# A change to a kernel

A Trainium2 kernel in raw Bass. Each change is traced through the code before it is run; then its result is given, and at the end why.

## The inputs

From the reference program:

~~~python
kernel_name = 'mk_conv_preact_d1_conv_nchw192_ee3bb5'
~~~

The reference program's inputs, by name, type and shape:

~~~text
x: float32 [8, 192, 128, 128]
L0_conv_Wi: float32 [64, 192]
L0_conv_bi: float32 [64]
L0_conv_W_ih: float32 [192, 64]
L0_conv_W_hh: float32 [192, 64]
L0_conv_b_ih: float32 [192]
L0_conv_b_hh: float32 [192]
L0_conv_Wo: float32 [192, 64]
L0_conv_bo: float32 [192]
~~~

## The kernel

This version passes the check below.

~~~python
import concourse.bass as bass
from concourse import mybir
from contextlib import ExitStack
def gru_scan_2d_kernel(nc: bass.Bass, x, wi_t, bi, w_ih_t, w_hh_t, b_ih, b_hh, wo_t, bo,
                       avg_part, sel_low, sel_high_a, sel_high_b, out):
    fp32 = mybir.dt.float32
    ALU = mybir.AluOpType
    ACT = mybir.ActivationFunctionType
    B, C, HH, WW = x.shape
    D = wi_t.shape[1]
    P = 128
    GROUPS = 32
    EPS = 1e-5
    PX = HH * WW
    PAIRS = B // 2
    T = WW
    N = HH
    N2 = 2 * N
    TILE = 512
    TILES = PX // TILE
    XSLOTS = 4
    OSLOTS = 2
    CLOW = P
    CHIGH = C - CLOW
    SPART = C * PX // P
    CHUNK = 768
    CPI = SPART // CHUNK
    BNF = CHUNK // 2
    NSTAT = 2 * CPI
    UN = 4
    N_WEIGHT_LOADS = 6 + 2 * (5 + 3 * 4)
    assert CPI * UN == T and CHIGH == D == 64 and HH == WW == P
    x_px = x.rearrange("b c h w -> b c (h w)")
    out_px = out.rearrange("b c h w -> b c (h w)")
    x_flat = x.rearrange("b c h w -> b (c h w)").rearrange("b (p m) -> b p m", p=P)
    ctx = ExitStack()
    with ctx:
        def sb(name, shape, dt=fp32):
            return ctx.enter_context(nc.sbuf_tensor(name, shape, dt))
        def sem(name):
            return ctx.enter_context(nc.semaphore(name))
        seq = sb("seq", [P, PX])
        hsum = sb("hsum", [P, PX])
        xt = sb("xt", [P, XSLOTS, 3, TILE])
        ot = sb("ot", [P, OSLOTS, 3, TILE])
        sx = sb("sx", [P, 2, CHUNK])
        bn = sb("bn", [P, 2, NSTAT * 6])
        h = sb("h", [P, 2, 2, N2])
        r = sb("r", [P, 2, N2])
        z = sb("z", [P, 2, N2])
        t1 = sb("t1", [P, 2, N2])
        t2 = sb("t2", [P, 2, N2])
        n = sb("n", [P, 2, N2])
        d = sb("d", [P, 2, N2])
        e = sb("e", [P, 2, N2])
        wi_low = sb("wi_low", [P, D])
        wi_high = sb("wi_high", [P, P])
        wa = sb("wa", [P, D])
        wb = sb("wb", [P, D])
        wc = sb("wc", [P, P])
        wx = sb("wx", [P, 3, P])
        wh = sb("wh", [P, 3, P])
        wo_a = sb("wo_a", [P, P])
        wo_b = sb("wo_b", [P, P])
        wo_c = sb("wo_c", [P, P])
        s_avg = sb("s_avg", [P, P])
        s_low = sb("s_low", [P, P])
        s_ha = sb("s_ha", [P, P])
        s_hb = sb("s_hb", [P, P])
        bih = sb("bih", [P, 3])
        bhh = sb("bhh", [P, 3])
        brz = sb("brz", [P, 2])
        bi2 = sb("bi2", [P, 1])
        bo_low = sb("bo_low", [P, 1])
        bo_high = sb("bo_high", [P, 1])
        mv = sb("mv", [P, 2, 2])
        sm = sb("sm", [P, 12, 3])
        bseq = sb("bseq", [P, 1])
        spare = sb("spare", [P, 16])
        bank = [ctx.enter_context(nc.psum_tensor(f"bank{i}", [P, TILE], fp32)) for i in range(8)]
        rx_ps = [bank[0], bank[3]]
        hn_ps = [bank[1], bank[4]]
        z_ps = [bank[2], bank[5]]
        fin_ps = [bank[0:3], bank[3:6]]
        proj_ps = bank[6:8]
        stat_ps = bank[6]
        w_loaded = sem("w_loaded")
        w_zeroed = sem("w_zeroed")
        w_ready = sem("w_ready")
        x_loaded = [sem(f"x_loaded{i}") for i in range(XSLOTS)]
        x_finished = sem("x_finished")
        out_stored = [sem(f"out_stored{i}") for i in range(OSLOTS)]
        sx_loaded = [sem(f"sx_loaded{i}") for i in range(2)]
        sx_used = [sem(f"sx_used{i}") for i in range(2)]
        stat_dve = sem("stat_dve")
        stat_pe = sem("stat_pe")
        stat_sd = sem("stat_sd")
        seq_ready = sem("seq_ready")
        proj_ready = sem("proj_ready")
        fin_ready = sem("fin_ready")
        pre_r = [sem(f"pre_r{c}") for c in range(2)]
        pre_n = [sem(f"pre_n{c}") for c in range(2)]
        pre_z = [sem(f"pre_z{c}") for c in range(2)]
        r_ready = [sem(f"r_ready{c}") for c in range(2)]
        z_ready = [sem(f"z_ready{c}") for c in range(2)]
        t1_ready = [sem(f"t1_ready{c}") for c in range(2)]
        t2_ready = [sem(f"t2_ready{c}") for c in range(2)]
        n_ready = [sem(f"n_ready{c}") for c in range(2)]
        d_ready = [sem(f"d_ready{c}") for c in range(2)]
        e_ready = [sem(f"e_ready{c}") for c in range(2)]
        h_ready = [sem(f"h_ready{c}") for c in range(2)]
        h_added = [sem(f"h_added{c}") for c in range(2)]
        hsum_zeroed = sem("hsum_zeroed")
        H1 = T + 1
        NSD = 17
        NSP = 3
        seq_hw = seq[:, :].rearrange("p (h w) -> p h w", w=WW)
        hsum_hw = hsum[:, :].rearrange("p (h w) -> p h w", w=WW)
        def pixels(view, c, back, t):
            s = (T - 1) - t if back else t
            if c == 0:
                return view[:, :, bass.ds(s, 1)].rearrange("p h w -> p (h w)")
            return view[:, bass.ds(s, 1), :].rearrange("p h w -> p (h w)")
        block = ctx.enter_context(nc.Block())
        @block.sync
        def _(sp):
            loads = [(wi_low[:, :], wi_t[0:CLOW, :]), (s_avg[:, :], avg_part), (s_low[:, :], sel_low),
                     (s_ha[:, :], sel_high_a), (s_hb[:, :], sel_high_b)]
            bo_col = bo.rearrange("(c o) -> c o", o=1)
            bi_col = bi.rearrange("(c o) -> c o", o=1)
            loads.append((bo_low[:, :], bo_col[0:CLOW, :]))
            sp.wait_ge(w_zeroed, 1)
            for k in range(2):
                half = slice(k * D, (k + 1) * D)
                loads += [(wi_high[half, half], wi_t[CLOW:C, :]),
                          (wo_c[half, half], wo_t[:, CLOW:C]),
                          ((wo_a, wo_b)[k][half, :], wo_t[:, 0:CLOW]),
                          (bi2[half, :], bi_col),
                          (bo_high[half, :], bo_col[CLOW:C, :])]
                for g in range(3):
                    loads += [(wx[half, g, half], w_ih_t[:, g * D:(g + 1) * D]),
                              (wh[half, g, half], w_hh_t[:, g * D:(g + 1) * D]),
                              (bih[half, g:g + 1], b_ih.rearrange("(c o) -> c o", o=1)[g * D:(g + 1) * D, :]),
                              (bhh[half, g:g + 1], b_hh.rearrange("(c o) -> c o", o=1)[g * D:(g + 1) * D, :])]
            assert len(loads) == N_WEIGHT_LOADS
            for dst, src in loads:
                sp.dma_start(dst, src).then_inc(w_loaded, 16)
            def load_stats(pair):
                with sp.Fori(0, CPI) as i:
                    for a in range(2):
                        sp.wait_ge(sx_used[a], 1 + CPI * pair + i)
                        src = x_flat[bass.ds(2 * pair + a, 1), :, bass.ds(i * CHUNK, CHUNK)]
                        sp.dma_start(sx[:, a, :], src.rearrange("b p m -> (b p) m")).then_inc(sx_loaded[a], 16)
            def load_x(pair, i, s):
                img = 2 * pair
                px = bass.ds((i + s) * TILE, TILE)
                def src(k, lo, hi):
                    return x_px[bass.ds(img + k, 1), lo:hi, px].rearrange("b c n -> (b c) n")
                sp.dma_start(xt[:, s, 0, :], src(0, 0, CLOW)).then_inc(x_loaded[s], 16)
                sp.dma_start(xt[:, s, 1, :], src(1, 0, CLOW)).then_inc(x_loaded[s], 16)
                sp.dma_start(xt[0:D, s, 2, :], src(0, CLOW, C)).then_inc(x_loaded[s], 16)
                sp.dma_start(xt[D:P, s, 2, :], src(1, CLOW, C)).then_inc(x_loaded[s], 16)
            def pair_loads(g, stats):
                for s in range(XSLOTS):
                    sp.wait_ge(x_finished, TILES * g + s + 1)
                    load_x(g, 0, s)
                with sp.Fori(1, TILES // XSLOTS) as j:
                    i = j * XSLOTS
                    for s in range(XSLOTS):
                        sp.wait_ge(proj_ready, TILES * g + i + s - XSLOTS + 1)
                        load_x(g, i, s)
                if stats:
                    load_stats(g + 1)
                for s in range(XSLOTS):
                    sp.wait_ge(proj_ready, TILES * g + TILES - XSLOTS + s + 1)
                    load_x(g, 0, s)
                with sp.Fori(1, TILES // XSLOTS) as j:
                    i = j * XSLOTS
                    for s in range(XSLOTS):
                        sp.wait_ge(x_finished, TILES * g + i + s + 1)
                        load_x(g, i, s)
            load_stats(0)
            with sp.Fori(0, PAIRS - 1) as g:
                pair_loads(g, True)
            pair_loads(PAIRS - 1, False)
        @block.gpsimd
        def _(pool):
            for w in (wi_high, wo_a, wo_b, wo_c, wx):
                pool.memset(w[:], 0.0)
            pool.memset(wh[:], 0.0).then_inc(w_zeroed, 1)
            with pool.Fori(0, PAIRS) as g:
                with pool.Fori(0, T // 2) as j:
                    t0 = j * 2
                    pool.wait_ge(hsum_zeroed, g + 1)
                    for u in range(2):
                        for c in range(2):
                            pool.wait_ge(h_ready[c], H1 * g + t0 + u + 2)
                            pool.wait_ge(h_added[1 - c], 1 + T * g + t0 + u + c)
                            for back in range(2):
                                px = pixels(hsum_hw, c, back, t0 + u)
                                ins = pool.tensor_tensor(px, px, h[:, c, (u + 1) % 2, back * N:(back + 1) * N],
                                                         ALU.add)
                            ins.then_inc(h_added[c], 1)
        @block.scalar
        def _(act):
            with act.Fori(0, PAIRS) as g:
                act.wait_ge(stat_dve, NSD * g + 6)
                act.activation(sm[:, 1, :], sm[:, 0, :], ACT.Sqrt).then_inc(stat_sd, 1)
                act.wait_ge(stat_dve, NSD * g + NSD)
                with act.Fori(0, TILES // 2) as j:
                    i = j * 2
                    for s in range(2):
                        act.wait_ge(proj_ready, TILES * g + i + s + 1)
                        act.activation(seq[:, bass.ds((i + s) * TILE, TILE)], proj_ps[s][:, :], ACT.Identity,
                                       bias=bseq[:, 0:1]).then_inc(seq_ready, 1)
                with act.Fori(0, T) as t:
                    for c in range(2):
                        act.wait_ge(pre_r[c], T * g + t + 1)
                        act.activation(r[:, c, :], rx_ps[c][:, 0:N2], ACT.Sigmoid, bias=brz[:, 0:1])\
                           .then_inc(r_ready[c], 1)
                        act.wait_ge(pre_z[c], T * g + t + 1)
                        act.activation(z[:, c, :], z_ps[c][:, 0:N2], ACT.Sigmoid, bias=brz[:, 1:2])\
                           .then_inc(z_ready[c], 1)
                        act.wait_ge(t2_ready[c], 1 + T * g + t + 1)
                        act.activation(n[:, c, :], t2[:, c, :], ACT.Tanh, bias=bih[:, 2:3])\
                           .then_inc(n_ready[c], 1)
                def store(i, s):
                    act.wait_ge(x_finished, XSLOTS + TILES * g + i + s + 1)
                    px = bass.ds((i + s) * TILE, TILE)
                    def dst(k, lo, hi):
                        return out_px[bass.ds(2 * g + k, 1), lo:hi, px].rearrange("b c n -> (b c) n")
                    act.dma_start(dst(0, 0, CLOW), ot[:, s, 0, :]).then_inc(out_stored[s], 16)
                    act.dma_start(dst(1, 0, CLOW), ot[:, s, 1, :]).then_inc(out_stored[s], 16)
                    act.dma_start(dst(0, CLOW, C), ot[0:D, s, 2, :]).then_inc(out_stored[s], 16)
                    act.dma_start(dst(1, CLOW, C), ot[D:P, s, 2, :]).then_inc(out_stored[s], 16)
                with act.Fori(0, TILES // OSLOTS) as j:
                    i = j * OSLOTS
                    for s in range(OSLOTS):
                        store(i, s)
            for s in range(OSLOTS):
                act.wait_ge(out_stored[s], 64 * (PAIRS * TILES // OSLOTS + 1))
        @block.tensor
        def _(pe):
            pe.wait_ge(w_loaded, 16 * N_WEIGHT_LOADS)
            pe.wait_ge(w_ready, 4)
            with pe.Fori(0, PAIRS) as g:
                pe.wait_ge(stat_dve, NSD * g + 2)
                pe.matmul(stat_ps[:, 0:2], s_avg[:, :], mv[:, :, 0], start=True, stop=True).then_inc(stat_pe, 1)
                pe.wait_ge(stat_dve, NSD * g + 5)
                pe.matmul(stat_ps[:, 8:10], s_low[:, :], mv[:, 0, :], start=True, stop=True)
                pe.matmul(stat_ps[:, 10:12], s_low[:, :], mv[:, 1, :], start=True, stop=True)
                pe.matmul(stat_ps[:, 12:14], s_ha[:, :], mv[:, 0, :], start=True, stop=False)
                pe.matmul(stat_ps[:, 12:14], s_hb[:, :], mv[:, 1, :], start=False, stop=True).then_inc(stat_pe, 1)
                pe.wait_ge(stat_dve, NSD * g + 13)
                pe.matmul(stat_ps[:, 16:17], wi_high[:, :], sm[:, 8, 2:3], start=True, stop=False,
                          skip_group_check=True)
                pe.matmul(stat_ps[0:D, 16:17], wi_low[:, :], sm[:, 8, 0:1], start=False, stop=True,
                          skip_group_check=True)
                pe.matmul(stat_ps[D:P, 16:17], wi_low[:, :], sm[:, 8, 1:2], start=False, stop=True,
                          skip_group_check=True).then_inc(stat_pe, 1)
                with pe.Fori(0, TILES // XSLOTS) as j:
                    i = j * XSLOTS
                    pe.wait_ge(stat_dve, NSD * g + NSD)
                    pe.wait_ge(x_finished, XSLOTS + TILES * g)
                    for s in range(XSLOTS):
                        pe.wait_ge(x_loaded[s], 64 * (2 * (TILES // XSLOTS) * g + 1) + 16 * i)
                        pe.wait_ge(seq_ready, TILES * g + i + s + 1)
                        ps = proj_ps[s % 2]
                        pe.matmul(ps[:, :], wc[:, :], xt[:, s, 2, :], start=True, stop=False, skip_group_check=True)
                        pe.matmul(ps[0:D, :], wa[:, :], xt[:, s, 0, :], start=False, stop=True,
                                  skip_group_check=True)
                        pe.matmul(ps[D:P, :], wb[:, :], xt[:, s, 1, :], start=False, stop=True,
                                  skip_group_check=True).then_inc(proj_ready, 1)
                with pe.Fori(0, T // 2) as j:
                    t0 = j * 2
                    pe.wait_ge(seq_ready, 2 + TILES * (g + 1))
                    for u in range(2):
                        t = t0 + u
                        for c in range(2):
                            rx, hn, zz = rx_ps[c], hn_ps[c], z_ps[c]
                            def x_part(ps, col, gate, start):
                                for back in range(2):
                                    pe.matmul(ps[:, col + back * N:col + (back + 1) * N], wx[:, gate, :],
                                              pixels(seq_hw, c, back, t), start=start and back == 0, stop=False,
                                              skip_group_check=True)
                            pe.wait_ge(z_ready[c], 1 + T * g + t)
                            x_part(zz, 0, 1, True)
                            pe.wait_ge(t2_ready[c], 1 + T * g + t)
                            x_part(rx, 0, 0, True)
                            x_part(rx, N2, 2, False)
                            pe.wait_ge(h_ready[c], H1 * g + t + 1)
                            hc = h[:, c, u, :]
                            pe.matmul(rx[:, 0:N2], wh[:, 0, :], hc, start=False, stop=True,
                                      skip_group_check=True).then_inc(pre_r[c], 1)
                            pe.matmul(hn[:, 0:N2], wh[:, 2, :], hc, start=True, stop=True,
                                      skip_group_check=True).then_inc(pre_n[c], 1)
                            pe.matmul(zz[:, 0:N2], wh[:, 1, :], hc, start=False, stop=True,
                                      skip_group_check=True).then_inc(pre_z[c], 1)
                with pe.Fori(0, TILES // 2) as j:
                    i = j * 2
                    for c in range(2):
                        pe.wait_ge(h_added[c], 1 + T * (g + 1))
                    for s in range(2):
                        pe.wait_ge(x_finished, XSLOTS - 1 + TILES * g + i + s)
                        hs = hsum[:, bass.ds((i + s) * TILE, TILE)]
                        pe.matmul(fin_ps[s][0][:, :], wo_a[:, :], hs, start=True, stop=True)
                        pe.matmul(fin_ps[s][1][:, :], wo_b[:, :], hs, start=True, stop=True)
                        pe.matmul(fin_ps[s][2][:, :], wo_c[:, :], hs, start=True, stop=True).then_inc(fin_ready, 1)
        @block.vector
        def _(dve):
            tokens = [(x_finished, XSLOTS), (seq_ready, 2), (fin_ready, 1)] + [(o, 64) for o in out_stored]
            for c in range(2):
                tokens += [(s, 1) for s in (h_added[c], z_ready[c], t2_ready[c], sx_used[c])]
            for k, (token, count) in enumerate(tokens):
                dve.memset(spare[:, k:k + 1], 0.0).then_inc(token, count)
            dve.wait_ge(w_loaded, 16 * N_WEIGHT_LOADS)
            dve.tensor_tensor(brz[:, :], bih[:, 0:2], bhh[:, 0:2], ALU.add).then_inc(w_ready, 1)
            dve.tensor_scalar(wo_a[:, :], wo_a[:, :], 0.25, None, ALU.mult).then_inc(w_ready, 1)
            dve.tensor_scalar(wo_b[:, :], wo_b[:, :], 0.25, None, ALU.mult).then_inc(w_ready, 1)
            dve.tensor_scalar(wo_c[:, :], wo_c[:, :], 0.25, None, ALU.mult).then_inc(w_ready, 1)
            def chunk_stats(pair, i, a):
                dve.wait_ge(sx_loaded[a], 16 * (CPI * pair + i + 1))
                for k in range(2):
                    ins = dve.bn_stats(bn[:, a, :].rearrange("p (s k) -> p s k", k=12)[:, bass.ds(i, 1), 6 * k:6 * k + 6]
                                       .rearrange("p s k -> p (s k)"), sx[:, a, k * BNF:(k + 1) * BNF])
                ins.then_inc(sx_used[a], 1)
            def scan(g, stats):
                with dve.Fori(0, T // UN) as i:
                    for u in range(UN):
                        t = UN * i + u
                        for c in range(2):
                            old, new = h[:, c, u % 2, :], h[:, c, (u + 1) % 2, :]
                            k = T * g + t + 1
                            dve.wait_ge(pre_n[c], k)
                            dve.wait_ge(r_ready[c], k)
                            dve.scalar_tensor_tensor(out=t1[:, c, :], in0=hn_ps[c][:, 0:N2],
                                                     scalar=bhh[:, 2:3], in1=r[:, c, :], op0=ALU.add,
                                                     op1=ALU.mult).then_inc(t1_ready[c], 1)
                            dve.wait_ge(t1_ready[c], k)
                            dve.tensor_tensor(t2[:, c, :], rx_ps[c][:, N2:2 * N2], t1[:, c, :], ALU.add)\
                               .then_inc(t2_ready[c], 1)
                            if stats and u == 1:
                                chunk_stats(g + 1, i, c)
                            dve.wait_ge(n_ready[c], k)
                            dve.tensor_tensor(d[:, c, :], old, n[:, c, :], ALU.subtract).then_inc(d_ready[c], 1)
                            dve.wait_ge(z_ready[c], k + 1)
                            dve.wait_ge(d_ready[c], k)
                            dve.tensor_tensor(e[:, c, :], z[:, c, :], d[:, c, :], ALU.mult).then_inc(e_ready[c], 1)
                            dve.wait_ge(e_ready[c], k)
                            dve.wait_ge(h_added[c], T * g + t)
                            dve.tensor_tensor(new, n[:, c, :], e[:, c, :], ALU.add).then_inc(h_ready[c], 1)
            def stat_chain(g):
                base = NSD * g
                def done(k):
                    dve.wait_ge(stat_dve, base + k)
                for c in range(2):
                    dve.wait_ge(h_added[c], 1 + T * g)
                    dve.wait_ge(sx_used[c], 1 + CPI * (g + 1))
                    dve.memset(h[:, c, 0, :], 0.0).then_inc(h_ready[c], 1)
                for a in range(2):
                    dve.bn_aggr(mv[:, a, :], bn[:, a, :]).then_inc(stat_dve, 1)
                done(2)
                dve.wait_ge(stat_pe, NSP * g + 1)
                dve.tensor_tensor(sm[:, 2, 0:2], mv[:, :, 0], stat_ps[:, 0:2], ALU.subtract).then_inc(stat_dve, 1)
                done(3)
                dve.tensor_tensor(sm[:, 3, 0:2], sm[:, 2, 0:2], sm[:, 2, 0:2], ALU.mult).then_inc(stat_dve, 1)
                done(4)
                dve.tensor_tensor(mv[:, :, 1], mv[:, :, 1], sm[:, 3, 0:2], ALU.add).then_inc(stat_dve, 1)
                dve.wait_ge(stat_pe, NSP * g + 2)
                chan = stat_ps[:, 8:14].rearrange("p (i k) -> p i k", k=2)
                dve.tensor_scalar(sm[:, 0, :], chan[:, :, 1], EPS, None, ALU.add).then_inc(stat_dve, 1)
                dve.tensor_copy(sm[:, 4, :], chan[:, :, 0]).then_inc(stat_dve, 1)
                dve.wait_ge(stat_sd, g + 1)
                dve.reciprocal(sm[:, 5, :], sm[:, 1, :]).then_inc(stat_dve, 1)
                done(8)
                dve.tensor_tensor(sm[:, 6, :], sm[:, 5, :], sm[:, 5, :], ALU.mult).then_inc(stat_dve, 1)
                done(9)
                dve.tensor_tensor(sm[:, 7, :], sm[:, 6, :], sm[:, 0, :], ALU.mult).then_inc(stat_dve, 1)
                done(10)
                dve.tensor_scalar(sm[:, 10, :], sm[:, 7, :], -0.5, 1.5, ALU.mult, ALU.add).then_inc(stat_dve, 1)
                done(11)
                dve.tensor_tensor(sm[:, 11, :], sm[:, 5, :], sm[:, 10, :], ALU.mult).then_inc(stat_dve, 1)
                done(12)
                dve.scalar_tensor_tensor(out=sm[:, 8, :], in0=sm[:, 4, :], scalar=-1.0, in1=sm[:, 11, :],
                                         op0=ALU.mult, op1=ALU.mult).then_inc(stat_dve, 1)
                dve.tensor_scalar(wa[:, :], wi_low[:, :], sm[:, 11, 0:1], None, ALU.mult).then_inc(stat_dve, 1)
                dve.tensor_scalar(wb[:, :], wi_low[:, :], sm[:, 11, 1:2], None, ALU.mult).then_inc(stat_dve, 1)
                dve.tensor_scalar(wc[:, :], wi_high[:, :], sm[:, 11, 2:3], None, ALU.mult).then_inc(stat_dve, 1)
                dve.wait_ge(stat_pe, NSP * g + 3)
                dve.tensor_tensor(bseq[:, :], stat_ps[:, 16:17], bi2[:, :], ALU.add).then_inc(stat_dve, 1)
                dve.wait_ge(fin_ready, 1 + TILES * g)
                dve.memset(hsum[:, :], 0.0).then_inc(hsum_zeroed, 1)
            def finish(g):
                with dve.Fori(0, TILES // XSLOTS) as j:
                    i = j * XSLOTS
                    for s in range(XSLOTS):
                        o = s % OSLOTS
                        dve.wait_ge(x_loaded[s], 64 * ((2 * g + 1) * (TILES // XSLOTS) + 1) + 16 * i)
                        if s < OSLOTS:
                            dve.wait_ge(out_stored[o], 64 * ((TILES // OSLOTS) * g + 1) + 32 * i)
                        else:
                            dve.wait_ge(out_stored[o], 64 * ((TILES // OSLOTS) * g + 2) + 32 * i)
                        dve.wait_ge(fin_ready, 1 + TILES * g + i + s + 1)
                        for k in range(3):
                            ins = dve.scalar_tensor_tensor(
                                out=ot[:, o, k, :], in0=fin_ps[s % 2][k][:, :],
                                scalar=(bo_low if k < 2 else bo_high)[:, 0:1], in1=xt[:, s, k, :],
                                op0=ALU.add, op1=ALU.add)
                        ins.then_inc(x_finished, 1)
            with dve.Fori(0, CPI) as i:
                for a in range(2):
                    chunk_stats(0, i, a)
            with dve.Fori(0, PAIRS - 1) as g:
                stat_chain(g)
                scan(g, True)
                finish(g)
            stat_chain(PAIRS - 1)
            scan(PAIRS - 1, False)
            finish(PAIRS - 1)
def kernel(x, L0_conv_Wi, L0_conv_bi, L0_conv_W_ih, L0_conv_W_hh, L0_conv_b_ih, L0_conv_b_hh, L0_conv_Wo, L0_conv_bo):
    import numpy as np
    import concourse.bacc as bacc
    from concourse.bass_utils import run_bass_kernel_spmd
    part = np.arange(128) // 4
    chan = np.arange(192) // 6
    share = np.float32(0.25)
    avg_part = (part[:, None] == part[None, :]).astype(np.float32) * share
    sel = (part[:, None] == chan[None, :]).astype(np.float32) * share
    sel_high_a = np.zeros((128, 128), np.float32)
    sel_high_b = np.zeros((128, 128), np.float32)
    sel_high_a[:, 0:64] = sel[:, 128:192]
    sel_high_b[:, 64:128] = sel[:, 128:192]
    arrays = {
        "x": np.ascontiguousarray(x),
        "wi_t": np.ascontiguousarray(np.asarray(L0_conv_Wi).T),
        "bi": np.ascontiguousarray(L0_conv_bi),
        "w_ih_t": np.ascontiguousarray(np.asarray(L0_conv_W_ih).T),
        "w_hh_t": np.ascontiguousarray(np.asarray(L0_conv_W_hh).T),
        "b_ih": np.ascontiguousarray(L0_conv_b_ih),
        "b_hh": np.ascontiguousarray(L0_conv_b_hh),
        "wo_t": np.ascontiguousarray(np.asarray(L0_conv_Wo).T),
        "bo": np.ascontiguousarray(L0_conv_bo),
        "avg_part": avg_part,
        "sel_low": np.ascontiguousarray(sel[:, 0:128]),
        "sel_high_a": sel_high_a,
        "sel_high_b": sel_high_b,
    }
    nc = bacc.Bacc("TRN2", target_bir_lowering=False, num_devices=1)
    args = [nc.dram_tensor(name, a.shape, mybir.dt.from_np(a.dtype), kind="ExternalInput").ap()
            for name, a in arrays.items()]
    out = nc.dram_tensor("out", arrays["x"].shape, mybir.dt.float32, kind="ExternalOutput").ap()
    gru_scan_2d_kernel(nc, *args, out)
    return run_bass_kernel_spmd(nc, [arrays], core_ids=[0]).results[0]["out"]
~~~

## The check

Each version is built for the chip and then run in the instruction-level simulator with its race detector on. The run must end, and the outputs must be finite and agree with the reference within bounds. A version can fail by a data race, a semaphore race, a deadlock, NaN or inf, wrong values, a read of memory that it has not written, or a refusal by the build. The simulator fills memory that was never written with NaN and refuses most reads of bytes that still belong to an earlier tile.

## Change 1, to the kernel above

~~~diff
--- before.py
+++ after.py
@@ -4,6 +4,7 @@
 def gru_scan_2d_kernel(nc: bass.Bass, x, wi_t, bi, w_ih_t, w_hh_t, b_ih, b_hh, wo_t, bo,
                        avg_part, sel_low, sel_high_a, sel_high_b, out):
     fp32 = mybir.dt.float32
+    fp16 = mybir.dt.float16
     ALU = mybir.AluOpType
     ACT = mybir.ActivationFunctionType
     B, C, HH, WW = x.shape
@@ -28,6 +29,7 @@
     BNF = CHUNK // 2
     NSTAT = 2 * CPI
     UN = 4
+    PRO = SPART // (3 * TILE)
     N_WEIGHT_LOADS = 6 + 2 * (5 + 3 * 4)
     assert CPI * UN == T and CHIGH == D == 64 and HH == WW == P
     x_px = x.rearrange("b c h w -> b c (h w)")
@@ -39,7 +41,8 @@
             return ctx.enter_context(nc.sbuf_tensor(name, shape, dt))
         def sem(name):
             return ctx.enter_context(nc.semaphore(name))
-        seq = sb("seq", [P, PX])
+        seq_hi = sb("seq_hi", [P, PX], fp16)
+        seq_lo = sb("seq_lo", [P, PX], fp16)
         hsum = sb("hsum", [P, PX])
         xt = sb("xt", [P, XSLOTS, 3, TILE])
         ot = sb("ot", [P, OSLOTS, 3, TILE])
@@ -51,15 +54,20 @@
         t1 = sb("t1", [P, 2, N2])
         t2 = sb("t2", [P, 2, N2])
         n = sb("n", [P, 2, N2])
-        d = sb("d", [P, 2, N2])
-        e = sb("e", [P, 2, N2])
+        w = sb("w", [P, 2, N2])
+        v = sb("v", [P, 2, N2])
+        u_n = t1
+        h_hi = sb("h_hi", [P, 2, N2], fp16)
+        h_lo = sb("h_lo", [P, 2, N2], fp16)
         wi_low = sb("wi_low", [P, D])
         wi_high = sb("wi_high", [P, P])
         wa = sb("wa", [P, D])
         wb = sb("wb", [P, D])
         wc = sb("wc", [P, P])
-        wx = sb("wx", [P, 3, P])
-        wh = sb("wh", [P, 3, P])
+        w_parts = sb("w_parts", [P, 4, 3, P], fp16)
+        wx_hi, wx_lo, wh_hi, wh_lo = (w_parts[:, k] for k in range(4))
+        w_gru = hsum[:, 0:2 * 3 * P].rearrange("p (k g m) -> p k g m", k=2, g=3)
+        wx, wh = w_gru[:, 0], w_gru[:, 1]
         wo_a = sb("wo_a", [P, P])
         wo_b = sb("wo_b", [P, P])
         wo_c = sb("wo_c", [P, P])
@@ -69,14 +77,14 @@
         s_hb = sb("s_hb", [P, P])
         bih = sb("bih", [P, 3])
         bhh = sb("bhh", [P, 3])
-        brz = sb("brz", [P, 2])
+        brz = sb("brz", [P, 3])
         bi2 = sb("bi2", [P, 1])
         bo_low = sb("bo_low", [P, 1])
         bo_high = sb("bo_high", [P, 1])
         mv = sb("mv", [P, 2, 2])
         sm = sb("sm", [P, 12, 3])
         bseq = sb("bseq", [P, 1])
-        spare = sb("spare", [P, 16])
+        spare = sb("spare", [P, 32])
         bank = [ctx.enter_context(nc.psum_tensor(f"bank{i}", [P, TILE], fp32)) for i in range(8)]
         rx_ps = [bank[0], bank[3]]
         hn_ps = [bank[1], bank[4]]
@@ -106,15 +114,23 @@
         t1_ready = [sem(f"t1_ready{c}") for c in range(2)]
         t2_ready = [sem(f"t2_ready{c}") for c in range(2)]
         n_ready = [sem(f"n_ready{c}") for c in range(2)]
-        d_ready = [sem(f"d_ready{c}") for c in range(2)]
-        e_ready = [sem(f"e_ready{c}") for c in range(2)]
+        w_gate_ready = [sem(f"w_gate_ready{c}") for c in range(2)]
+        v_ready = [sem(f"v_ready{c}") for c in range(2)]
+        u_ready = [sem(f"u_ready{c}") for c in range(2)]
         h_ready = [sem(f"h_ready{c}") for c in range(2)]
+        hi_ready = [sem(f"hi_ready{c}") for c in range(2)]
+        lo_ready = [sem(f"lo_ready{c}") for c in range(2)]
+        SPLITS = [T + 1, T]
+        hi_seq_ready = sem("hi_seq_ready")
+        pro_loaded = [sem(f"pro_loaded{i}") for i in range(XSLOTS)]
+        pro_used = [sem(f"pro_used{i}") for i in range(XSLOTS)]
         h_added = [sem(f"h_added{c}") for c in range(2)]
         hsum_zeroed = sem("hsum_zeroed")
         H1 = T + 1
         NSD = 17
         NSP = 3
-        seq_hw = seq[:, :].rearrange("p (h w) -> p h w", w=WW)
+        seq_hi_hw = seq_hi[:, :].rearrange("p (h w) -> p h w", w=WW)
+        seq_lo_hw = seq_lo[:, :].rearrange("p (h w) -> p h w", w=WW)
         hsum_hw = hsum[:, :].rearrange("p (h w) -> p h w", w=WW)
         def pixels(view, c, back, t):
             s = (T - 1) - t if back else t
@@ -148,7 +164,7 @@
             def load_stats(pair):
                 with sp.Fori(0, CPI) as i:
                     for a in range(2):
-                        sp.wait_ge(sx_used[a], 1 + CPI * pair + i)
+                        sp.wait_ge(sx_used[a], 1 + CPI * (pair - 1) + i)
                         src = x_flat[bass.ds(2 * pair + a, 1), :, bass.ds(i * CHUNK, CHUNK)]
                         sp.dma_start(sx[:, a, :], src.rearrange("b p m -> (b p) m")).then_inc(sx_loaded[a], 16)
             def load_x(pair, i, s):
@@ -179,41 +195,65 @@
                     for s in range(XSLOTS):
                         sp.wait_ge(x_finished, TILES * g + i + s + 1)
                         load_x(g, i, s)
-            load_stats(0)
+            with sp.Fori(0, PRO // 2) as j:
+                for s in range(XSLOTS):
+                    sp.wait_ge(pro_used[s], 1 + j)
+                    src = x_flat[s // 2:s // 2 + 1, :, bass.ds((2 * j + s % 2) * 3 * TILE, 3 * TILE)]
+                    sp.dma_start(xt[:, s, :, :].rearrange("p k n -> p (k n)"), src.rearrange("b p m -> (b p) m"))\
+                      .then_inc(pro_loaded[s], 16)
+            for s in range(XSLOTS):
+                sp.wait_ge(pro_used[s], 1 + PRO // 2)
             with sp.Fori(0, PAIRS - 1) as g:
                 pair_loads(g, True)
             pair_loads(PAIRS - 1, False)
         @block.gpsimd
         def _(pool):
-            for w in (wi_high, wo_a, wo_b, wo_c, wx):
-                pool.memset(w[:], 0.0)
-            pool.memset(wh[:], 0.0).then_inc(w_zeroed, 1)
+            for weight in (wi_high, wo_a, wo_b, wo_c):
+                pool.memset(weight[:], 0.0)
+            pool.memset(w_gru, 0.0).then_inc(w_zeroed, 1)
+            def make_v(g, t, u, c):
+                pool.wait_ge(z_ready[c], 1 + T * g + t + 1)
+                pool.wait_ge(h_ready[c], H1 * g + t + 1)
+                pool.tensor_tensor(v[:, c, :], z[:, c, :], h[:, c, u, :], ALU.mult).then_inc(v_ready[c], 1)
+            def add_h(g, t, u, c):
+                pool.wait_ge(h_ready[c], H1 * g + t + 2)
+                pool.wait_ge(h_added[1 - c], 1 + T * g + t + c)
+                for back in range(2):
+                    px = pixels(hsum_hw, c, back, t)
+                    ins = pool.tensor_tensor(px, px, h[:, c, (u + 1) % 2, back * N:(back + 1) * N], ALU.add)
+                ins.then_inc(h_added[c], 1)
+            def step(g, t, u, first=False):
+                make_v(g, t, u, 0)
+                if not first:
+                    add_h(g, t - 1, (u + 1) % 2, 1)
+                make_v(g, t, u, 1)
+                add_h(g, t, u, 0)
             with pool.Fori(0, PAIRS) as g:
-                with pool.Fori(0, T // 2) as j:
-                    t0 = j * 2
-                    pool.wait_ge(hsum_zeroed, g + 1)
+                make_v(g, 0, 0, 0)
+                make_v(g, 0, 0, 1)
+                pool.wait_ge(hsum_zeroed, g + 1)
+                add_h(g, 0, 0, 0)
+                step(g, 1, 1)
+                with pool.Fori(1, T // 2) as j:
                     for u in range(2):
-                        for c in range(2):
-                            pool.wait_ge(h_ready[c], H1 * g + t0 + u + 2)
-                            pool.wait_ge(h_added[1 - c], 1 + T * g + t0 + u + c)
-                            for back in range(2):
-                                px = pixels(hsum_hw, c, back, t0 + u)
-                                ins = pool.tensor_tensor(px, px, h[:, c, (u + 1) % 2, back * N:(back + 1) * N],
-                                                         ALU.add)
-                            ins.then_inc(h_added[c], 1)
+                        step(g, 2 * j + u, u)
+                add_h(g, T - 1, 1, 1)
         @block.scalar
         def _(act):
             with act.Fori(0, PAIRS) as g:
                 act.wait_ge(stat_dve, NSD * g + 6)
                 act.activation(sm[:, 1, :], sm[:, 0, :], ACT.Sqrt).then_inc(stat_sd, 1)
+                act.preload_act_table(ACT.Sigmoid)
                 act.wait_ge(stat_dve, NSD * g + NSD)
                 with act.Fori(0, TILES // 2) as j:
-                    i = j * 2
                     for s in range(2):
-                        act.wait_ge(proj_ready, TILES * g + i + s + 1)
-                        act.activation(seq[:, bass.ds((i + s) * TILE, TILE)], proj_ps[s][:, :], ACT.Identity,
-                                       bias=bseq[:, 0:1]).then_inc(seq_ready, 1)
-                with act.Fori(0, T) as t:
+                        act.wait_ge(proj_ready, TILES * g + 2 * j + s + 1)
+                        act.activation(seq_hi[:, bass.ds((2 * j + s) * TILE, TILE)], proj_ps[s][:, :], ACT.Identity,
+                                       bias=bseq[:, 0:1]).then_inc(hi_seq_ready, 1)
+                def split_h(t, u, c):
+                    act.wait_ge(h_ready[c], H1 * g + t + 2)
+                    act.activation(h_hi[:, c, :], h[:, c, (u + 1) % 2, :], ACT.Copy).then_inc(hi_ready[c], 1)
+                def step(t, u, first=False):
                     for c in range(2):
                         act.wait_ge(pre_r[c], T * g + t + 1)
                         act.activation(r[:, c, :], rx_ps[c][:, 0:N2], ACT.Sigmoid, bias=brz[:, 0:1])\
@@ -221,9 +261,20 @@
                         act.wait_ge(pre_z[c], T * g + t + 1)
                         act.activation(z[:, c, :], z_ps[c][:, 0:N2], ACT.Sigmoid, bias=brz[:, 1:2])\
                            .then_inc(z_ready[c], 1)
+                        if c == 1:
+                            split_h(t, u, 0)
+                        elif not first:
+                            split_h(t - 1, (u + 1) % 2, 1)
+                        act.activation(w[:, c, :], z_ps[c][:, 0:N2], ACT.Sigmoid, bias=brz[:, 2:3], scale=-1.0)\
+                           .then_inc(w_gate_ready[c], 1)
                         act.wait_ge(t2_ready[c], 1 + T * g + t + 1)
                         act.activation(n[:, c, :], t2[:, c, :], ACT.Tanh, bias=bih[:, 2:3])\
                            .then_inc(n_ready[c], 1)
+                step(0, 0, first=True)
+                step(1, 1)
+                with act.Fori(1, T // 2) as j:
+                    for u in range(2):
+                        step(2 * j + u, u)
                 def store(i, s):
                     act.wait_ge(x_finished, XSLOTS + TILES * g + i + s + 1)
                     px = bass.ds((i + s) * TILE, TILE)
@@ -242,7 +293,7 @@
         @block.tensor
         def _(pe):
             pe.wait_ge(w_loaded, 16 * N_WEIGHT_LOADS)
-            pe.wait_ge(w_ready, 4)
+            pe.wait_ge(w_ready, 9)
             with pe.Fori(0, PAIRS) as g:
                 pe.wait_ge(stat_dve, NSD * g + 2)
                 pe.matmul(stat_ps[:, 0:2], s_avg[:, :], mv[:, :, 0], start=True, stop=True).then_inc(stat_pe, 1)
@@ -279,23 +330,27 @@
                         for c in range(2):
                             rx, hn, zz = rx_ps[c], hn_ps[c], z_ps[c]
                             def x_part(ps, col, gate, start):
-                                for back in range(2):
-                                    pe.matmul(ps[:, col + back * N:col + (back + 1) * N], wx[:, gate, :],
-                                              pixels(seq_hw, c, back, t), start=start and back == 0, stop=False,
-                                              skip_group_check=True)
-                            pe.wait_ge(z_ready[c], 1 + T * g + t)
+                                for k, (wt, parts) in enumerate(((wx_hi, (seq_hi_hw, seq_lo_hw)), (wx_lo, (seq_hi_hw,)))):
+                                    for view in parts:
+                                        for back in range(2):
+                                            pe.matmul(ps[:, col + back * N:col + (back + 1) * N], wt[:, gate, :],
+                                                      pixels(view, c, back, t), stop=False, skip_group_check=True,
+                                                      start=start and k == 0 and view is seq_hi_hw and back == 0)
+                            pe.wait_ge(w_gate_ready[c], 1 + T * g + t)
                             x_part(zz, 0, 1, True)
                             pe.wait_ge(t2_ready[c], 1 + T * g + t)
                             x_part(rx, 0, 0, True)
                             x_part(rx, N2, 2, False)
-                            pe.wait_ge(h_ready[c], H1 * g + t + 1)
-                            hc = h[:, c, u, :]
-                            pe.matmul(rx[:, 0:N2], wh[:, 0, :], hc, start=False, stop=True,
-                                      skip_group_check=True).then_inc(pre_r[c], 1)
-                            pe.matmul(hn[:, 0:N2], wh[:, 2, :], hc, start=True, stop=True,
-                                      skip_group_check=True).then_inc(pre_n[c], 1)
-                            pe.matmul(zz[:, 0:N2], wh[:, 1, :], hc, start=False, stop=True,
-                                      skip_group_check=True).then_inc(pre_z[c], 1)
+                            h_sets = ((rx, 0, pre_r, False), (hn, 2, pre_n, True), (zz, 1, pre_z, False))
+                            pe.wait_ge(hi_ready[c], SPLITS[c] * g + t + 1)
+                            for ps, gate, _, start in h_sets:
+                                for wt in (wh_lo, wh_hi):
+                                    pe.matmul(ps[:, 0:N2], wt[:, gate, :], h_hi[:, c, :], stop=False,
+                                              start=start and wt is wh_lo, skip_group_check=True)
+                            pe.wait_ge(lo_ready[c], SPLITS[c] * g + t + 1)
+                            for ps, gate, ready, _ in h_sets:
+                                pe.matmul(ps[:, 0:N2], wh_hi[:, gate, :], h_lo[:, c, :], start=False, stop=True,
+                                          skip_group_check=True).then_inc(ready[c], 1)
                 with pe.Fori(0, TILES // 2) as j:
                     i = j * 2
                     for c in range(2):
@@ -310,53 +365,72 @@
         def _(dve):
             tokens = [(x_finished, XSLOTS), (seq_ready, 2), (fin_ready, 1)] + [(o, 64) for o in out_stored]
             for c in range(2):
-                tokens += [(s, 1) for s in (h_added[c], z_ready[c], t2_ready[c], sx_used[c])]
+                tokens += [(s, 1) for s in (h_added[c], z_ready[c], w_gate_ready[c], t2_ready[c], sx_used[c])]
+            tokens += [(s, 1) for s in pro_used]
             for k, (token, count) in enumerate(tokens):
                 dve.memset(spare[:, k:k + 1], 0.0).then_inc(token, count)
             dve.wait_ge(w_loaded, 16 * N_WEIGHT_LOADS)
-            dve.tensor_tensor(brz[:, :], bih[:, 0:2], bhh[:, 0:2], ALU.add).then_inc(w_ready, 1)
+            dve.tensor_tensor(brz[:, 0:2], bih[:, 0:2], bhh[:, 0:2], ALU.add).then_inc(w_ready, 1)
             dve.tensor_scalar(wo_a[:, :], wo_a[:, :], 0.25, None, ALU.mult).then_inc(w_ready, 1)
             dve.tensor_scalar(wo_b[:, :], wo_b[:, :], 0.25, None, ALU.mult).then_inc(w_ready, 1)
             dve.tensor_scalar(wo_c[:, :], wo_c[:, :], 0.25, None, ALU.mult).then_inc(w_ready, 1)
+            dve.tensor_copy(wx_hi, wx).then_inc(w_ready, 1)
+            dve.tensor_copy(wh_hi, wh).then_inc(w_ready, 1)
+            dve.wait_ge(w_ready, 6)
+            dve.tensor_tensor(wx_lo, wx, wx_hi, ALU.subtract).then_inc(w_ready, 1)
+            dve.tensor_tensor(wh_lo, wh, wh_hi, ALU.subtract).then_inc(w_ready, 1)
+            dve.tensor_scalar(brz[:, 2:3], brz[:, 1:2], -1.0, None, ALU.mult).then_inc(w_ready, 1)
             def chunk_stats(pair, i, a):
-                dve.wait_ge(sx_loaded[a], 16 * (CPI * pair + i + 1))
+                dve.wait_ge(sx_loaded[a], 16 * (CPI * (pair - 1) + i + 1))
                 for k in range(2):
                     ins = dve.bn_stats(bn[:, a, :].rearrange("p (s k) -> p s k", k=12)[:, bass.ds(i, 1), 6 * k:6 * k + 6]
                                        .rearrange("p s k -> p (s k)"), sx[:, a, k * BNF:(k + 1) * BNF])
                 ins.then_inc(sx_used[a], 1)
             def scan(g, stats):
-                with dve.Fori(0, T // UN) as i:
+                def split_h(t, u, c):
+                    dve.wait_ge(hi_ready[c], SPLITS[c] * g + t + 2)
+                    dve.tensor_tensor(h_lo[:, c, :], h[:, c, (u + 1) % 2, :], h_hi[:, c, :], ALU.subtract)\
+                       .then_inc(lo_ready[c], 1)
+                def step(i, t, u, first=False):
+                    for c in range(2):
+                        k = T * g + t + 1
+                        dve.wait_ge(pre_n[c], k)
+                        dve.wait_ge(r_ready[c], k)
+                        dve.scalar_tensor_tensor(out=t1[:, c, :], in0=hn_ps[c][:, 0:N2], scalar=bhh[:, 2:3],
+                                                 in1=r[:, c, :], op0=ALU.add, op1=ALU.mult).then_inc(t1_ready[c], 1)
+                        dve.wait_ge(t1_ready[c], k)
+                        dve.tensor_tensor(t2[:, c, :], rx_ps[c][:, N2:2 * N2], t1[:, c, :], ALU.add)\
+                           .then_inc(t2_ready[c], 1)
+                        if c == 1:
+                            split_h(t, u % 2, 0)
+                        elif not first:
+                            split_h(t - 1, (u + 1) % 2, 1)
+                        if stats and u == 1:
+                            chunk_stats(g + 1, i, c)
+                        dve.wait_ge(n_ready[c], k)
+                        dve.wait_ge(w_gate_ready[c], k + 1)
+                        dve.wait_ge(t2_ready[c], k + 1)
+                        dve.tensor_tensor(u_n[:, c, :], w[:, c, :], n[:, c, :], ALU.mult).then_inc(u_ready[c], 1)
+                        dve.wait_ge(u_ready[c], k)
+                        dve.wait_ge(v_ready[c], k)
+                        dve.wait_ge(h_added[c], T * g + t)
+                        dve.tensor_tensor(h[:, c, (u + 1) % 2, :], u_n[:, c, :], v[:, c, :], ALU.add)\
+                           .then_inc(h_ready[c], 1)
+                for t in range(UN):
+                    step(0, t, t, first=t == 0)
+                with dve.Fori(1, T // UN) as i:
                     for u in range(UN):
-                        t = UN * i + u
-                        for c in range(2):
-                            old, new = h[:, c, u % 2, :], h[:, c, (u + 1) % 2, :]
-                            k = T * g + t + 1
-                            dve.wait_ge(pre_n[c], k)
-                            dve.wait_ge(r_ready[c], k)
-                            dve.scalar_tensor_tensor(out=t1[:, c, :], in0=hn_ps[c][:, 0:N2],
-                                                     scalar=bhh[:, 2:3], in1=r[:, c, :], op0=ALU.add,
-                                                     op1=ALU.mult).then_inc(t1_ready[c], 1)
-                            dve.wait_ge(t1_ready[c], k)
-                            dve.tensor_tensor(t2[:, c, :], rx_ps[c][:, N2:2 * N2], t1[:, c, :], ALU.add)\
-                               .then_inc(t2_ready[c], 1)
-                            if stats and u == 1:
-                                chunk_stats(g + 1, i, c)
-                            dve.wait_ge(n_ready[c], k)
-                            dve.tensor_tensor(d[:, c, :], old, n[:, c, :], ALU.subtract).then_inc(d_ready[c], 1)
-                            dve.wait_ge(z_ready[c], k + 1)
-                            dve.wait_ge(d_ready[c], k)
-                            dve.tensor_tensor(e[:, c, :], z[:, c, :], d[:, c, :], ALU.mult).then_inc(e_ready[c], 1)
-                            dve.wait_ge(e_ready[c], k)
-                            dve.wait_ge(h_added[c], T * g + t)
-                            dve.tensor_tensor(new, n[:, c, :], e[:, c, :], ALU.add).then_inc(h_ready[c], 1)
+                        step(i, UN * i + u, u)
             def stat_chain(g):
                 base = NSD * g
                 def done(k):
                     dve.wait_ge(stat_dve, base + k)
                 for c in range(2):
                     dve.wait_ge(h_added[c], 1 + T * g)
-                    dve.wait_ge(sx_used[c], 1 + CPI * (g + 1))
+                    dve.wait_ge(sx_used[c], 1 + CPI * g)
                     dve.memset(h[:, c, 0, :], 0.0).then_inc(h_ready[c], 1)
+                    dve.memset(h_hi[:, c, :], 0.0).then_inc(hi_ready[c], 1)
+                    dve.memset(h_lo[:, c, :], 0.0).then_inc(lo_ready[c], 1)
                 for a in range(2):
                     dve.bn_aggr(mv[:, a, :], bn[:, a, :]).then_inc(stat_dve, 1)
                 done(2)
@@ -390,6 +464,14 @@
                 dve.tensor_tensor(bseq[:, :], stat_ps[:, 16:17], bi2[:, :], ALU.add).then_inc(stat_dve, 1)
                 dve.wait_ge(fin_ready, 1 + TILES * g)
                 dve.memset(hsum[:, :], 0.0).then_inc(hsum_zeroed, 1)
+            def project(g):
+                with dve.Fori(0, TILES // 2) as j:
+                    for s in range(2):
+                        dve.wait_ge(hi_seq_ready, TILES * g + 2 * j + s + 1)
+                        px = bass.ds((2 * j + s) * TILE, TILE)
+                        dve.scalar_tensor_tensor(out=seq_lo[:, px], in0=proj_ps[s][:, :], scalar=bseq[:, 0:1],
+                                                 in1=seq_hi[:, px], op0=ALU.add, op1=ALU.subtract)\
+                           .then_inc(seq_ready, 1)
             def finish(g):
                 with dve.Fori(0, TILES // XSLOTS) as j:
                     i = j * XSLOTS
@@ -407,14 +489,22 @@
                                 scalar=(bo_low if k < 2 else bo_high)[:, 0:1], in1=xt[:, s, k, :],
                                 op0=ALU.add, op1=ALU.add)
                         ins.then_inc(x_finished, 1)
-            with dve.Fori(0, CPI) as i:
-                for a in range(2):
-                    chunk_stats(0, i, a)
+            with dve.Fori(0, PRO // 2) as j:
+                for s in range(XSLOTS):
+                    dve.wait_ge(pro_loaded[s], 16 * (j + 1))
+                    flat = xt[:, s, :, :].rearrange("p k n -> p (k n)")
+                    per = 3 * TILE // BNF
+                    for k in range(per):
+                        ins = dve.bn_stats(bn[:, s // 2, bass.ds((2 * j + s % 2) * 6 * per + 6 * k, 6)],
+                                           flat[:, k * BNF:(k + 1) * BNF])
+                    ins.then_inc(pro_used[s], 1)
             with dve.Fori(0, PAIRS - 1) as g:
                 stat_chain(g)
+                project(g)
                 scan(g, True)
                 finish(g)
             stat_chain(PAIRS - 1)
+            project(PAIRS - 1)
             scan(PAIRS - 1, False)
             finish(PAIRS - 1)
 def kernel(x, L0_conv_Wi, L0_conv_bi, L0_conv_W_ih, L0_conv_W_hh, L0_conv_b_ih, L0_conv_b_hh, L0_conv_Wo, L0_conv_bo):
~~~

### Trace

1. The hunks, in order.
 - Head: adds `fp16` and `PRO = SPART // (3 * TILE)`.
 - Buffers: `seq` becomes fp16 `seq_hi`/`seq_lo`. `d`, `e` become `w`, `v`, and `u_n` aliases `t1`. Adds `h_hi`, `h_lo`, `w_parts`. `wx`, `wh` become views of `hsum`. `brz` has 3 columns, `spare` 32.
 - Semaphores: adds `w_gate_ready`, `v_ready`, `u_ready`, `hi_ready`, `lo_ready`, `hi_seq_ready`, `pro_loaded`, `pro_used`.
 - SP: `load_stats` counts from `pair - 1`; a prologue loads statistics through `xt`.
 - Pool: computes z*h and staggers the sum adds.
 - ACT: writes `seq_hi`, `h_hi`, `w`, and preloads a table.
 - PE: three fp16 products per fp32 product.
 - DVE: weight splits, `split_h`, `project`, prologue statistics, a changed `sx_used` wait in `stat_chain`.

2. Space, in bytes per partition. `seq_hi`+`seq_lo`+`hsum` = 131072; `xt` 24576; `ot` 12288; `sx` 6144; `bn` 3072; `h` 4096; seven gate buffers 14336; `h_hi`/`h_lo` 2048; weights and selectors about 8450; small ones about 450. The sum is about 206530 against about 212,800 usable. It fits.

3. Weights inside `hsum`. Pool clears `w_gru`, then increments `w_zeroed`; SP waits for it before loading; DVE waits for all of `w_loaded`. Copies make `w_ready` 6, `dve.wait_ge(w_ready, 6)` orders the subtractions and the read of `brz[:, 1:2]`, and the total is 9. Does `dve.memset(hsum...)` overwrite them too early? PE waits `w_ready, 9` before its statistics matmuls, and DVE waits `stat_pe` before that memset. Closed.

4. Prologue indices. SPART = 192*16384/128 = 24576, PRO = 16, so 8 trips. Slot `s` holds image `s // 2`, chunk `2j + s % 2`, 1536 elements. `per` = 4. The `bn` offset at j=0, s=0 is 0; at j=4, s=1 it is 216; at j=7, s=3, k=3 it is 360+18, ending at 384, the row length. All 64 records are written. `pro_used[s]` starts at 1 by token, ends at 9, and SP waits for 9 before `load_x` reuses `xt`. Tokens total 19, below 32.

5. Statistics for later pairs. For pair 1, SP waits `sx_used` 1+i and DVE waits `sx_loaded` 16*(i+1). These start from zero correctly, since the prologue no longer uses `sx`.

6. The wait before aggregation. The earlier `dve.wait_ge(sx_used[c], 1 + CPI * (g + 1))` at g=0 required 33, hence completion of the prologue's final `bn_stats`. It is now `1 + CPI * g`, which is 1 at g=0, and the token memset at kernel start supplies that. `pro_used` is awaited only by SP. Does anything else on DVE observe these writes before `dve.bn_aggr(mv[:, a, :], bn[:, a, :])`? The last prologue instructions are four `bn_stats` into `bn[:, 1, 288:384]` with `ins.then_inc(pro_used[s], 1)`. Next come `wait_ge(h_added[c], 1)` (token), `wait_ge(sx_used[c], 1)` (token) and six memsets whose increments DVE does not await. Then `bn_aggr` reads. No wait observes an increment made at or after the final `bn_stats`. The last `pro_loaded` wait is met by a DMA that precedes them.

7. Is queue order enough there? The Trainium skill's VectorE page says the DRAIN does not make a same-engine read-after-write safe and that a semaphore is needed; it also measured that one intervening DVE op removes the stale read. Six memsets stand between, so silicon values may well be right, but this is timing rather than an ordering edge. The code's other same-engine RAWs, such as `t1_ready`, `u_ready` and `done(k)`, are each fenced. This access remains unordered by any semaphore.

8. Projection. ACT writes `seq_hi` and increments `hi_seq_ready`; DVE then reads the same bank and increments `seq_ready`. PE tile m waits for m+1 with two tokens, hence tile m-2 was fully read. ACT and DVE do not read one bank together. PE's scan waits `2 + TILES*(g+1)`, covering both halves.

9. Split counts. `hi_ready[0]` gets one memset plus 128 splits = T+1; `hi_ready[1]` gets one memset plus 127 = T. This matches `SPLITS`. At t=0 PE needs 1 (memset), at t=64 needs 65, at t=127 needs 128. Next pair's memset increment follows DVE's own wait on ACT's last split, so the two incrementers are ordered.

10. Reuse of `h_hi`. ACT overwrites `h_hi[0]` at step t after waiting `pre_z[0]` of t, whose matmul follows PE's last read of `h_hi[0]` in that step. `h_hi[1]` for t-1 is likewise behind `pre_z[1]`. `h_lo` follows `hi_ready`. `u_n` over `t1` waits `t2_ready` k+1. `z` and `v` are protected by `v_ready`, then `h_ready`, then `hi_ready`, then PE's `pre_z`.

11. Progress. At step t, c=0, ACT's split of h[1] from t-1 needs only DVE's step t-1, whose tanh was already issued. Pool issues v[1] for t-1 before that. DVE's c=0 split then releases PE's c=1 matmuls. In Pool, `add_h(t-1,1)` waits for h_added[0] = 1+Tg+t, supplied by the previous step. The final `add_h(g, T - 1, 1, 1)` completes T adds. No cycle appears.

12. PSUM groups and arithmetic. Only the first `wx_hi`/`seq_hi` product with back=0 starts zz and rx; hn starts with `wh_lo`. The rest accumulate or first-write cleared bits. `w_gate_ready` is ACT's last read of zz. sigmoid(-x-b) = 1-z, so w*n+z*h is the GRU update, and dropping lo*lo costs little precision. fp16 pairs are legal operands. The text of `preload_act_table` is not shown; nothing rests on it.

13. Weighing. The later pairs and the scan appear sound. The remaining fault is step 6: at g=0, `bn_aggr` reads `bn` with its only fence weakened to a token. It occurs on every run, before any scan. A race detector that requires semaphore edges between pipelined instructions of one engine should report it as a data race; one that accepts intervening instructions would let it through. The forecast is a data race on `bn`.

Verdict before the run: it fails with a data race (chance of passing: 36 in 100).

### Result

The version failed with a data race.

~~~text
RaceCondition: Single-core race (core 0)
READ(bn) without proper synchronization with prior op WRITE(bn) which is DVE instruction #141, but this READ is only synchronized with DVE instructions through #140.
Prior Instruction I-1656 : DVE BNStats out=[dt.float32@bn_set:R[DVE_tmp_1665][[768, 128], [1, 6]]] in=[dt.float32@xt_set:[[6144, 128], [1, 384]]] 
Current Instruction I-1804 : DVE BNStatsAggregate out=[dt.float32@mv_set:[[4, 128], [1, 2]]] in=[dt.float32@bn_set:[[768, 128], [1, 384]]]  update:S[stat_dve]++1
~~~

## Trying a fix

Step 6 found this fault. Counted from one, 28 setup operations and seven trips of 16 `bn_stats` make #140; #141 opens the last trip, which no DVE wait covers before `bn_aggr`. DVE must wait for `pro_used` 9 on each slot, once, after the loop.

~~~diff
--- before.py
+++ after.py
@@ -499,4 +499,6 @@
                                            flat[:, k * BNF:(k + 1) * BNF])
                     ins.then_inc(pro_used[s], 1)
+            for s in range(XSLOTS):
+                dve.wait_ge(pro_used[s], 1 + PRO // 2)
             with dve.Fori(0, PAIRS - 1) as g:
                 stat_chain(g)
~~~

Each `pro_used[s]` gets one token and eight increments, so a wait for 9 counts the last `bn_stats` of every slot and needs nothing later from DVE: no deadlock and no new increment. Later pairs are already fenced by `sx_used`, which step 5 supports. The risk left is a second fault in the scan or the projection that the early stop hid; the orderings recounted there look closed, so a pass is likely. Chance of passing: 85 in 100.

The patched version passed the check.

The run confirms that waiting for 9 on all four `pro_used` semaphores closes the `bn` race and that no second fault stops the check; the patched version was not run on a chip. The patch cures the fault. The try's "on each slot" asks for more than the check needs: the message counts the synchronised DVE instructions as a prefix, "through #140", and the ninth increment of `pro_used[3]` comes from the last `bn_stats`, so by that count a wait for 9 on slot 3 alone covers all 16 writes. It gives up only the freedom of the six memsets in `stat_chain` to start before the last `bn_stats` has finished. Later aggregations need no mending: `1 + CPI * g` then counts the previous scan's chunks.

## Why change 1 failed

The deciding rule comes from the message: the read must be synchronised with the write, even on one engine. Before the change, `1 + CPI * (g + 1)` required 33 at g=0, so all 32 chunks per image had signalled before `bn_aggr`.

The Trainium skill's VectorE page also wants a semaphore, but measured that one intervening DVE operation removes the stale read. Six memsets intervene here, so a chip would likely read correctly; this pair was not run on a chip.

The trace in hindsight. The trace's forecast was right, and step 6 decided it.

One detail in step 6 is false: "four `bn_stats` into `bn[:, 1, 288:384]`". Slot 3 at j=7 starts at (14 + 1) * 24 = 360, so the four write 360:384. Step 4 has the correct 360. Step 6 also looked only at those last four; the gap holds all 16 writes of the trip, and the message names the first. Step 2 puts the small buffers at about 450 bytes; their declared sizes sum to 340, and the total still fits.

The failing run settles the doubt of steps 7 and 13: intervening memsets do not satisfy the detector. The patched version's pass bears out the judgement in step 13 that the later pairs and the scan are sound under this check.

To carry over. When a prologue moves to new buffers and semaphores, check that the first consumer waits on the new counter, or on something ordered after the writes it reads, since an old wait with a shifted base may be met by its start token. Do this even when producer and consumer share the Vector engine.
